# A change to a kernel

A Trainium2 kernel in raw Bass for eight cores. Each change is traced through the code before it is run; then its result is given, and at the end why.

## The inputs

The reference program's inputs, by name, type and shape, before any split over the cores:

~~~text
L0_attn_x: float32 [4, 2048, 2048]
L0_attn_Wq: float32 [2048, 1024]
L0_attn_Wk: float32 [2048, 1024]
L0_attn_Wkg1: float32 [2048, 16]
L0_attn_Wkg2: float32 [16, 1024]
L0_attn_bkg2: float32 [1024]
L0_attn_Wv: float32 [2048, 2048]
L0_attn_Wg: float32 [2048, 2048]
L0_attn_bg: float32 [2048]
L0_attn_Wo: float32 [2048, 2048]
L0_ffn_w_gate: float32 [8192, 2048]
L0_ffn_w_up: float32 [8192, 2048]
L0_ffn_w_down: float32 [2048, 8192]
~~~

## The kernel

This version passes the check below. Parts that the changes do not touch are left out, as marked.

~~~python
import contextlib
import numpy as np
import concourse.bass as bass
import concourse.mybir as mybir
from concourse.bass_utils import run_bass_kernel_spmd
F32 = mybir.dt.float32
BF16 = mybir.dt.bfloat16
FP16 = mybir.dt.float16
FP8 = mybir.dt.float8e4
I8T = mybir.dt.int8
AF = mybir.ActivationFunctionType
OP = mybir.AluOpType
AX = mybir.AxisListType
D = 2048
H = 8
DV = 256
CH = 128
TOK = 1024
NCH = TOK // CH
# ... lines 20 to 31 left out
    return np.ascontiguousarray(h, np.float32)
def tile_cols(w, m=128):
    di, no = w.shape
    t = w.reshape(di // 128, 128, no // m, m).transpose(2, 1, 0, 3)
    return np.ascontiguousarray(t.reshape(no // m * 128, di // 128 * m))
HS = 0.125
# ... lines 38 to 44 stand in the diff
    def __call__(self, instr, sem=None):
        sem = self.sem if sem is None else sem
        self.n[sem.name] = self.n.get(sem.name, 0) + 1
        self.last = (sem, self.n[sem.name])
        instr.then_inc(sem, 1)
        return self.last
# ... lines 51 to 66 left out
STEPS_GU = gate_up_order()
# ... lines 68 to 83 left out
        self.i, self.slot, self.what, self.step = i, i % RING, what, step
# ... lines 85 to 91 left out
def entry_table():
# ... lines 93 to 119 left out
    for eng in SUMS_ATT:
        add_sum(eng, (0, 1, 2))
    pe, dma, nd, sd = 0.0, 0.0, 0, None
    for s, (kind, oc, grps) in enumerate(STEPS_GU):
# ... lines 124 to 129 left out
        while n < len(grps) and s >= NS - 2:
# ... lines 131 to 133 left out
            elif sums_left["d"] and not sums_left["u"] and dma + JOB <= pe:
# ... lines 135 to 137 left out
            elif sd and not sums_left["d"] and s > sd + 3 and dma + JOB + COPY <= pe:
# ... lines 139 to 165 left out
ENTS, ENT_AT, JOBS = entry_table()
SUMS, FJOBS = JOBS[:len(SUMS_ATT)], JOBS[len(SUMS_ATT):]
def sums_done(kind, eng):
    return max([j.count for j in JOBS if j.entry is None and j.eng == eng and
# ... lines 170 to 259 left out
    return (u // 4, u % 4) if u < 8 else (2 + u % 2, (u - 8) // 2)
RU, B4, n_ru, n_b4 = {}, {}, 0, 0
for d in range(5):
    for c in range(NCH):
        us = [("v", d, c)] + ([("s", d, 0), ("s", d, 1)] if c == 1 else []) if d < 4 else []
        for u in us + ([("g", d - 1, c)] if d else []):
# ... lines 266 to 273 stand in the diff
    B4[("o", h, vh)] = n_b4
    n_b4 += 1
def pj(g, j):
    return 15 - j if g else j
def build():
    nc = bass.Bass("TRN2", target_bir_lowering=False)
    din = lambda name, shape: nc.dram_tensor(name, shape, F32, kind="ExternalInput").ap()
# ... lines 281 to 283 left out
    wk = din("wk", [2 * 128, 16 * 512])
# ... lines 285 to 295 left out
    c_f = din("c_f", [128, 272])
# ... lines 297 to 301 left out
    RA = lambda name, shape, dt: top.enter_context(nc.sbuf_tensor(name, shape, dt))
    SEM = lambda name: top.enter_context(nc.semaphore(name))
    hi_t = RA("hi_t", [128, 384], FP16)
    cf_t = RA("cf_t", [128, 272], F32)
# ... lines 306 to 313 left out
    rstdo = RA("rstdo", [128, 2 * NCH], F32)
# ... lines 315 to 326 left out
    idf_t, ones_t, bg_c = cf_t[:, 0:128], cf_t[:, 128:256], cf_t[:, 256:272]
# ... lines 328 to 332 left out
    KB = 1024
    O_X, O_R, O_P0, O_K, O_Q0, O_Q1 = 0, 32 * KB, 64 * KB, 96 * KB, 128 * KB, 144 * KB
    O_W, O_M = 160 * KB, 184 * KB
    assert BASE + O_M + 20 * KB <= nc.sbuf_usable_end
    def AT(name, shape, dt, off):
        return nc.alloc_sbuf_tensor_at(name, shape, dt, offset=BASE + off)
    P2 = [AT("P2_0", [128, 64, 512], FP16, O_P0), AT("P2_1", [128, 64, 512], FP16, O_X)]
    x_res = AT("x_res", [128, NCH, D], BF16, O_X)
    xq = [AT(f"xq{g}", [128, 16, 512], BF16, (O_Q0, O_Q1)[g]) for g in range(2)]
    wfb = [AT(f"wfb{i}", [128, D], F32, off) for i, off in enumerate(
        [O_W + 8 * KB * i for i in range(3)] + [O_X + 8 * KB * i for i in range(4)] + [O_M + 8 * KB])]
    tq = [AT(f"tq{i}", [128, 16, 128], FP8, O_M + 2 * KB * ((i - 2) % RING + (4 if i < 2 else 0)))
          for i in range(RING)]
    sig_scr = [AT(f"sig_scr{i}", [128, 512], FP16, O_M + (8 + i) * KB) for i in range(4)]
    bc_g = [AT(f"bc_g{i}", [128, 512], F32, O_M + (12 + 2 * i) * KB) for i in range(2)]
    wk_t = AT("wk_t", [128, 16, 1024], BF16, O_X)
    xT = AT("xT", [128, 16, 1024], BF16, O_R)
    Z = AT("Z", [128, H, 16, 128], BF16, O_P0)
    UL = AT("UL", [128, 256], FP16, O_P0)
    xh_pre = AT("xh_pre", [128, NCH, D], BF16, O_K)
    kp = AT("kp", [128, NCH, 1024], BF16, O_Q0)
    bk_tmp = AT("bk_tmp", [65, 1024], F32, O_Q0)
# ... lines 355 to 361 stand in the diff
    wkg1_t = AT("wkg1_t", [128, 16, 16], BF16, O_M + 18 * KB + 512)
    im_t = AT("im_t", [128, 256], BF16, O_M + 19 * KB)
    dl = AT("dl", [128, H * NCH], F32, O_M + 19 * KB + 512)
    bso = AT("bso", [128, 2 * NCH, 6], F32, O_M + 18 * KB)
    mvo = AT("mvo", [128, 2 * NCH, 2], F32, O_M + 18 * KB + 512)
    idb_t, mask_t = im_t[:, 0:128], im_t[:, 128:256]
    kq = AT("kq", [128, H, NCH, 2, CH], BF16, O_K)
    o_h = AT("o_h", [128, H, NCH, DV], FP16, O_K)
    wq_s = [AT(f"wq_s{i}", [128, 16, 128], BF16, O_Q0 + 4 * KB * i) for i in range(4)]
    gkln = AT("gkln", [128, 1024], FP16, O_Q1)
    gkc = AT("gkc", [128, NCH, CH], F32, O_Q1 + 2 * KB)
    e1 = AT("e1", [128, 1024], BF16, O_Q1 + 6 * KB)
    e3 = AT("e3", [128, 1024], BF16, O_Q1 + 8 * KB)
    rmask = AT("rmask", [128, NCH, CH], FP16, O_Q1 + 10 * KB)
    wv_s = [AT(f"wv_s{i}", [128, 16, 2 * DV], BF16, off)
            for i, off in enumerate((O_X, O_Q0 + 4 * KB, O_P0, O_X))]
    wg_s = [AT(f"wg_s{i}", [128, 16, DV], BF16, O_X + 16 * KB + 8 * KB * i) for i in range(2)]
    P_T = [AT(f"P_T{g}", [128, 16, 512], BF16, (O_Q0, O_Q1)[g]) for g in range(2)]
    v_p = AT("v_p", [128, NCH, 2 * DV], BF16, O_M)
    ketm = AT("ketm", [128, 2, 2, 2, CH], BF16, O_M + 8 * KB)
    amT = AT("amT", [128, 2, 2, 2, CH], BF16, O_M + 10 * KB)
    T_s = [AT(f"T_s{i}", [128, 2, DV], F32, O_M + (12 + 2 * i) * KB) for i in range(2)]
    S_b = [AT(f"S_b{i}", [128, 2, DV], BF16, O_M + (16 + i) * KB) for i in range(2)]
    wo_s = [AT(f"wo_s{b}", [128, 16, 512], BF16, O_P0 + 16 * KB * b) for b in (1, 0, 2, 3)]
    a_t = [AT(f"a_t{c}", [128, D], FP16, O_M + 4 * KB * c) for c in range(CPG)]
    ps = [top.enter_context(nc.psum_tensor(f"ps{i}", [128, 512], F32)) for i in range(8)]
    psb = [t[:].bitcast(BF16) for t in ps]
    psh = [t[:].bitcast(FP16) for t in ps]
# ... lines 390 to 392 left out
    SLOTS = [xT_q + xh, xT_q + xh] + [
        [quad(P2[g], q) for q in range(16)] + [quad(xq[g], q).bitcast(FP16) for q in range(4)]
        for g in range(2)]
    XQ_DST = [[quad(xq[g], q) for q in range(4)] for g in range(2)] + [
        [SLOTS[2 + g][XF[2 + g].idx[q]].bitcast(BF16) for q in range(16)] for g in range(2)]
    y_t = [[SLOTS[2 + g][XF[2 + g].free[c]] for c in range(CPG)] for g in range(2)]
    late = [SLOTS[2][XF[2].idx[q]] for q in range(16)]
    x1_t = [[late[g * 4 + c].bitcast(BF16) for c in range(CPG)] for g in range(2)]
    out_t = [[late[8 + 2 * c + h].bitcast(F32) for h in range(2)] for c in range(CPG)]
# ... lines 402 to 414 stand in the diff
    s_wq = [SEM(f"wq_loaded{i}") for i in range(4)]
    s_qm, s_qe, s_ked = SEM("q_mm"), SEM("q_decayed"), SEM("k_decayed")
    s_wv, s_wg = [SEM(f"wv_loaded{i}") for i in range(4)], [SEM(f"wg_loaded{i}") for i in range(2)]
    s_rm, s_re = SEM("proj_mm"), SEM("proj_evacuated")
    s_sig2 = SEM("gate_sigmoid")
    s_b4, s_b4e = SEM("bank4_mm"), SEM("bank4_copied")
    s_am, s_amk = SEM("a_mm"), SEM("a_masked")
    s_kv, s_tu, s_sb = SEM("kv_mm"), SEM("state_updated"), SEM("state_bf")
# ... lines 423 to 428 left out
    s_wab, s_wav = SEM("weight_abs"), SEM("weight_abs_vector")
# ... lines 430 to 467 left out
            return tern_d[i * 128:(i + 1) * 128, :]
        r = 2 * i + "gu".index(kind)
        return tern_gu[r * 128:(r + 1) * 128, :]
    def int8_tile(x, i):
        buf = SLOTS[x.n][x.A[i % 4 // 2]].bitcast(I8T)
# ... lines 473 to 478 stand in the diff
        c = x_chunk(n)
        return t1p[n % 2][0:16, :] if n < 8 else t1o[0:16, c * 128:(c + 1) * 128]
    def tensor_program(t):
        t.wait_ge(s_cst[0], 16 * 5)
        t.wait_ge(s_set, 2)
        def x_transposes(n):
            t.wait_ge(s_lx, n + 1)
            for half in range(2):
                u = 2 * n + half
                if u >= 2:
                    t.wait_ge(s_xte, u - 1)
                for i in range(8):
                    j = half * 8 + i
                    mm = t.transpose(out=psb[4 + half][:, i * 128:(i + 1) * 128],
                                     in_=xhat_dst(n)[:, j * 128:(j + 1) * 128], identity=idb_t)
                mm.then_inc(s_xtp, 1)
        def gate1(n):
            c = x_chunk(n)
            t.wait_ge(s_xte, 2 * n + 2)
            if n >= 1:
                t.wait_ge(s_t1c, n)
            for j in range(16):
                mm = t.matmul(out=ps[7][0:16, 0:128], lhsT=wkg1_t[:, j, :],
                              rhs=xT[:, j, c * 128:(c + 1) * 128], start=(j == 0), stop=(j == 15))
            mm.then_inc(s_t1m, 1)
# ... lines 504 to 511 left out
        def suffix(n, half):
            w = 2 * n + half
            t.wait_ge(s_gk, w + 1)
            t.matmul(out=ps[2 + half][:, 0:512], lhsT=UL[:, 0:128],
                     rhs=gk[n % 2][:, half * 512:(half + 1) * 512], start=(n == 0), stop=True,
                     skip_group_check=True).then_inc(s_um, 1)
        def suffix_rest(n, half):
            w = 2 * n + half
            t.wait_ge(s_dec, w + 1)
            t.matmul(out=ps[2 + half][:, 0:512], lhsT=UL[:, 128:256],
# ... lines 522 to 567 stand in the diff
                t.wait_ge(s_t1c, 16)
            else:
                t.wait_ge(s_gkl, h)
            for half in range(2):
                mm = t.matmul(out=ps[4 + half][:, 0:512], lhsT=wkg2_t[:, h * 128:(h + 1) * 128],
# ... lines 573 to 575 left out
        for m in range(16):
            h, half = m // 2, m % 2
            t.wait_ge(s_ke, m - 3) if m >= 4 else t.wait_ge(s_ze, 29 + m)
            for j in range(16):
                mm = t.matmul(out=ps[m % 4][:, 0:512], lhsT=wk_t[:, j, h * 128:(h + 1) * 128],
# ... lines 581 to 597 left out
        def bank_free(r):
            if r >= 3:
                t.wait_ge(s_re, r - 2)
            elif r == 0:
# ... lines 602 to 632 left out
        def block(e, r):
            n, b = 4 * e + r, B4[("k", e, r)]
            t.wait_ge(s_ked, 2 * e + 2)
            if n == 0:
                t.wait_ge(s_gkl, H)
            t.wait_ge(s_b4e, b)
# ... lines 639 to 645 left out
                for hh in range(2):
                    mm = t.matmul(out=ps[3][:, (2 * i + hh) * 128:(2 * i + hh + 1) * 128],
                                  lhsT=kq[:, 2 * e + hh, 2 * r + i, 0, :],
                                  rhs=kq[:, 2 * e + hh, 2 * r + i, 1, :], start=True, stop=True)
            mm.then_inc(s_am, 1)
# ... lines 651 to 659 stand in the diff
            n, r = 8 * e + c, 4 * e + c // 2
            t.wait_ge(s_re, RU[("v", e, c)] + 1)
            if c < 7:
                if 7 * e + c >= 1:
                    t.wait_ge(s_tu, 2 * (7 * e + c))
                t.wait_ge(s_b4e, B4[("k", e, c // 2)] + 1)
# ... lines 666 to 682 left out
        for d in range(5):
            e, f = d - 1, d - 2
            for c in range(NCH):
                if e >= 0 and not (d == 4 and c == 7):
                    chunk(e, c)
                if d < 4:
                    values(d, c)
                    if c == 1:
                        state0(d, 0)
# ... lines 692 to 701 stand in the diff
                    gates(e, c)
        def wo_part(G, u, js):
            cb, ci = wo_order(G, u)
            for j in js:
                mm = t.matmul(out=ps[u % 4][:, 0:512],
# ... lines 707 to 713 left out
            t.wait_ge(s_we, 16 * G + u - 3)
            wo_part(G, u, range(16))
        t.wait_ge(s_re, n_ru)
        t.wait_ge(s_amk, 16)
        t.wait_ge(s_b4e, B4[("o", 5, 1)] + 1)
# ... lines 719 to 724 stand in the diff
        t.wait_ge(s_b4e, n_b4)
        for ci in range(CPG):
            wo_part(0, ci, range(12, 16))
        def weight_sums(n):
            t.wait_ge(s_sr, n + 1)
            t.wait_ge(s_oe, 4 * NCH) if n == 0 else t.wait_ge(s_bcc, 4 if n == 1 or DOWN_FIRST else 5)
            t.matmul(out=ps[7][:, 0:1], lhsT=ones_t, rhs=sred[:, 0:1], start=True,
                     stop=True).then_inc(s_sm, 1)
        bank16 = psh[4:7]
        max16, bank7 = psh[7], ps[7]
        def prep_transposes(x, c):
            t.wait_ge(s_xh, x.n * CPG + c + 1)
            if x.n == 0 and c == 0:
                t.wait_ge(s_b4e, n_b4)
                t.wait_ge(s_tu, 7 * H)
                t.wait_ge(s_oe, 4 * NCH)
# ... lines 741 to 836 left out
        for step in range(WO0 + 4, 0):
            beside(step)
            wo_unit(step >= WO1, step - (WO1 if step >= WO1 else WO0))
        for step in range(NSTEP):
# ... lines 841 to 845 left out
    def vector_program(v):
        own = Own(v, own_v)
# ... lines 848 to 852 left out
        def x_stats(n):
            v.wait_ge(s_xin[n % 2], 16 * (n // 2 + 1))
            if n >= 1:
                own.wait()
            for i in range(4):
                own(v.bn_stats(out=bst[:, 0, 6 * i:6 * i + 6],
                               in_=xin[n % 2][:, i * 512:(i + 1) * 512]))
            own.wait()
            if n >= 2:
                v.wait_ge(s_lx, n - 1)
            own(v.bn_aggr(out=mvx[:, n % 2, :], in_=bst[:, 0, :]), s_lv)
        def x_norm(n):
            v.wait_ge(s_lr, n + 1)
            if n >= 10:
                v.wait_ge(s_xtp, 2 * (n - 1))
            v.tensor_scalar(out=xhat_dst(n), in0=xin[n % 2][:], scalar1=mvx[:, n % 2, 0:1],
                            scalar2=rstdx[:, n % 2:n % 2 + 1], op0=OP.subtract,
                            op1=OP.mult).then_inc(s_lx, 1)
        def t1_copy(n):
            v.wait_ge(s_t1m, n + 1)
            if 2 <= n < 8:
                v.wait_ge(s_zm, 2 * (n - 1))
# ... lines 875 to 884 stand in the diff
                job_loaded(v, j)
                own(v.tensor_reduce(out=scol[:, j.col:j.col + 1], in_=wfb[j.slot][:], axis=AX.X,
                                    op=OP.add, apply_absolute_value=True), s_wav)
        x_stats(0)
        x_norm(0)
        v.wait_ge(s_cst[0], 16 * 5)
# ... lines 891 to 915 stand in the diff
        own(v.memset(rmask[:, :, 0:1], 0.0))
        own.wait()
        def decay_scan(h):
            v.wait_ge(s_gkl, h + 1)
            if h >= 1:
                v.wait_ge(s_e, h)
            v.tensor_tensor_scan(out=gkc[:].rearrange("p c f -> p (c f)"),
                                 data0=rmask[:].rearrange("p c f -> p (c f)"), data1=gkln[:],
                                 initial=0.0, op0=OP.mult, op1=OP.add).then_inc(s_sc, 1)
        decay_scan(0)
        for h in range(H):
# ... lines 927 to 929 left out
            for half in range(2):
                m = 2 * h + half
                v.wait_ge(s_qm, m + 1)
                v.tensor_tensor(out=kq[:, h, 4 * half:4 * half + 4, 1, :],
# ... lines 934 to 936 left out
                                op=OP.mult).then_inc(s_qe, 1)
            v.wait_ge(s_ke, 2 * h + 2)
            v.tensor_tensor(out=kq[:, h, :, 0, :], in0=kq[:, h, :, 0, :],
                            in1=e3[:].rearrange("p (c f) -> p c f", c=NCH),
                            op=OP.mult).then_inc(s_ked, 1)
# ... lines 942 to 951 left out
        def gates(e, n):
            r, h, oc, half = RU[("g", e, n)], 2 * e + n // 4, n // 2 % 2, n % 2
            dst = P_T[half][:, pj(half, 2 * h + oc), :]
            v.wait_ge(s_sig2, 8 * e + n + 1)
            v.scalar_tensor_tensor(out=dst, in0=ps[r % 3][:, 0:512],
                                   scalar=bg_c[:, 2 * h + oc:2 * h + oc + 1], in1=dst, op0=OP.add,
                                   op1=OP.mult).then_inc(s_re, 1)
        def block(e, r):
            n = 4 * e + r
            v.wait_ge(s_b4, B4[("k", e, r)] + 1)
            v.tensor_copy(out=ketm[:, n % 2].rearrange("p c h f -> p (c h f)"),
                          in_=psb[4][:, 0:512]).then_inc(s_b4e, 1)
            v.wait_ge(s_am, n + 1)
            v.tensor_tensor(out=amT[:, n % 2].rearrange("p c h f -> p (c h) f"),
                            in0=ps[3][:, 0:512].rearrange("p (c f) -> p c f", c=4),
                            in1=mask_t[:, None, :].to_broadcast([128, 4, CH]),
                            op=OP.mult).then_inc(s_amk, 1)
        def state_bf(e, c):
# ... lines 970 to 974 left out
            for hh in range(2):
                own.need(tok_T.get((e % 2, hh)))
                src, dst, col = T_s[e % 2][:, hh, :], S_b[n % 2][:, hh, :], 8 * (2 * e + hh) + c - 1
                if c == 0:
                    i = v.tensor_copy(out=dst, in_=src)
                else:
                    i = v.tensor_scalar(out=dst, in0=src, scalar1=dl[:, col:col + 1], scalar2=None,
                                        op0=OP.mult, op1=OP.bypass)
                tok_S[e % 2, hh] = own(i, s_sb)
        def state(e, c):
            v.wait_ge(s_kv, 7 * e + c + 1)
            for hh in range(2):
# ... lines 987 to 990 left out
                else:
                    i = v.scalar_tensor_tensor(out=T, in0=T, scalar=dl[:, col:col + 1], in1=kv,
                                               op0=OP.mult, op1=OP.add)
                tok_T[e % 2, hh] = own(i, s_tu)
        def o_stats(e, c):
            v.wait_ge(s_oe, 8 * e + c + 1)
            for hh in range(2):
                own(v.bn_stats(out=bso[:, 2 * c + hh, :], in_=o_h[:, 2 * e + hh, c, :]))
        def o_aggr(e):
            own.wait()
            if e >= 1:
# ... lines 1002 to 1010 stand in the diff
                own(i, s_on if n == 2 * NCH - 1 else None)
        def gate_o(h, vh):
            v.wait_ge(s_b4, B4[("o", h, vh)] + 1)
# ... lines 1014 to 1020 stand in the diff
            for c in range(NCH):
                if e >= 0 and c < 7:
                    state(e, c)
                    state_bf(e, c + 1)
                if d < 4:
                    values(d, c)
                    if c == 1:
                        state0(d, 0)
# ... lines 1029 to 1038 stand in the diff
                    o_stats(f, 7)
                    o_aggr(f)
                if e >= 0:
# ... lines 1042 to 1052 stand in the diff
        def wo_stats(G, u):
            cb, ci = wo_order(G, u)
            v.wait_ge(s_we, 16 * G + u + 1)
            a = a_t[ci % 2 if G else ci]
            own(v.bn_stats(out=bstw[:, ci, 6 * cb:6 * cb + 6], in_=a[:, cb * 512:(cb + 1) * 512]))
            if cb == 3:
                own.wait()
                own(v.bn_aggr(out=mvw[:, ci, :], in_=bstw[:, ci, :]), s_av)
        def x1_sum(G, ci):
            a = a_t[ci % 2 if G else ci]
            v.wait_ge(s_ar, 4 * G + ci + 1)
            tok = own(v.tensor_scalar(out=a[:], in0=a[:], scalar1=mvw[:, ci, 0:1],
                                      scalar2=rstdw[:, ci:ci + 1], op0=OP.subtract, op1=OP.mult))
# ... lines 1066 to 1076 left out
        def weight_scales(n):
            col = slice(n, n + 1)
            v.wait_ge(s_sm, n + 1)
            own(v.tensor_scalar(out=s_col[:, col], in0=ps[7][:, 0:1], scalar1=1.0 / (D * I8),
                                scalar2=EPS, op0=OP.mult, op1=OP.max))
            own.wait()
            own(v.tensor_scalar(out=s127[:, col], in0=s_col[:, col], scalar1=1.0 / 127.0,
                                scalar2=None, op0=OP.mult, op1=OP.bypass))
            own(v.reciprocal(out=is_col[:, col], in_=s_col[:, col]), s_sc2)
        weight_sums(0)
        bank7, max16 = ps[7], psh[7]
        written = [{} for _ in XF]
        scaled = [None] * len(XF)
        def clamp(e):
            v.wait_ge(s_wsc, e.job.count)
            wait_slot(v, e)
            if e.i == 2:
                v.wait_ge(s_x1, NCH)
# ... lines 1095 to 1103 left out
        def xhat(x, c):
# ... lines 1105 to 1107 left out
            v.tensor_scalar(out=xh[c], in0=x_res[:, x.n * CPG + c, :], scalar1=mv[:, c, 0:1],
                            scalar2=rstd[:, c:c + 1], op0=OP.subtract,
                            op1=OP.mult).then_inc(s_xh, 1)
# ... lines 1111 to 1135 left out
        def diag(x, i, col):
            d = SLOTS[x.n][x.M if i else x.spare].bitcast(F32)[:, 512:1024]
            own.wait()
            for c in range(CPG):
                own(v.tensor_scalar(out=d[:, c * 128:(c + 1) * 128], in0=idf_t,
                                    scalar1=col[:, c:c + 1], scalar2=None, op0=OP.mult,
                                    op1=OP.bypass), s_dg if c == CPG - 1 else None)
        def columns(x):
# ... lines 1144 to 1148 left out
            if x.n < 2:
                own(v.tensor_scalar(out=am1[g][:], in0=amx[:], scalar1=CW2 / HS, scalar2=EPS,
                                    op0=OP.mult, op1=OP.max))
# ... lines 1152 to 1154 left out
                own(v.tensor_scalar(out=kcol[:], in0=kcol[:], scalar1=127.0 * CW2 / HS, scalar2=None,
                                    op0=OP.mult, op1=OP.bypass))
                diag(x, 0, kcol)
                own(v.tensor_scalar(out=gcol[:], in0=am1[g][:], scalar1=s127[:, 0:1], scalar2=None,
                                    op0=OP.mult, op1=OP.bypass))
                diag(x, 1, gcol)
            else:
                own(v.tensor_tensor(out=amx[:], in0=amx[:], in1=am1[g][:], op=OP.mult))
                own.wait()
                own(v.tensor_scalar(out=gcol[:], in0=amx[:], scalar1=CW8 / HS, scalar2=EPS,
                                    op0=OP.mult, op1=OP.max))
# ... lines 1166 to 1168 left out
                own(v.tensor_tensor(out=kcol[:], in0=kcol[:], in1=am1[g][:], op=OP.mult))
                own.wait()
                own(v.tensor_scalar(out=kcol[:], in0=kcol[:], scalar1=127.0 * CW8 / HS, scalar2=None,
                                    op0=OP.mult, op1=OP.bypass))
                diag(x, 0, kcol)
                own(v.tensor_scalar(out=deq8[g][:], in0=gcol[:], scalar1=s127[:, 2:3], scalar2=None,
                                    op0=OP.mult, op1=OP.bypass))
        def bcast_copy(x, i):
            v.wait_ge(s_bc, x.b_bc + i + 1)
            dst = bc_g[x.n][:] if i else SLOTS[x.n][x.spare].bitcast(F32)[:, 0:512]
            tok = own(v.tensor_copy(out=dst, in_=bank7[:, 0:512]), s_bcc)
            if i == 0:
                scaled[x.n] = tok
        def quantise(x, i):
# ... lines 1183 to 1187 left out
            v.tensor_tensor(out=int8_tile(x, i).rearrange("p (j f) -> p j f", j=4),
                            in0=S[x.idx[i]].rearrange("p (j f) -> p j f", j=4),
                            in1=k.unsqueeze(1).to_broadcast([128, 4, 512]),
                            op=OP.mult).then_inc(s_q8, 1)
# ... lines 1192 to 1200 left out
        def final_sum(g, c):
            v.wait_ge(s_fr, g + 1)
            tok = own(v.tensor_scalar(out=y_t[g][c], in0=y_t[g][c], scalar1=mv[:, c, 0:1],
                                      scalar2=rstd[:, c:c + 1], op0=OP.subtract, op1=OP.mult))
# ... lines 1205 to 1240 left out
        def silu(keep):
            while len(pending) > keep:
# ... lines 1243 to 1245 left out
                silu_at[0] = own(v.tensor_tensor(out=P, in0=P, in1=sig_scr[n % 4][:], op=OP.mult), s_sg)
        silu_at, n_gate = [None], [0]
        def gate_up(step):
            kind, oc, _ = STEPS_GU[step]
            if step == FIRST_C:
                v.wait_ge(s_x1s, 16)
                for slot in range(3, 7):
                    wait_job(v, [j for j in JOBS if j.slot == slot][-1])
            if step in (FIRST_UP, NGU - 1):
                silu(0)
            for k, g in UNITS[step]:
                P = P2[g][:, oc, :]
                v.wait_ge(s_gu, k + 1)
                if kind == "g":
                    tok = own(v.tensor_tensor(out=P, in0=ps[k % 4][:, 0:512], in1=bc_g[g][:],
                                              op=OP.mult), s_gue)
# ... lines 1262 to 1264 left out
                else:
                    own.need(silu_at[0])
                    own(v.scalar_tensor_tensor(out=P, in0=ps[k % 4][:, 0:512], scalar=s127[:, 1:2],
                                               in1=P, op0=OP.mult, op1=OP.mult), s_gue)
        for step in range(WO0, 0):
# ... lines 1270 to 1275 left out
            wo_stats(int(step >= WO1), step - (WO1 if step >= WO1 else WO0))
        for step in range(NSTEP):
# ... lines 1278 to 1297 left out
    def scalar_program(s):
        own = Own(s, own_a)
        s.wait_ge(s_set, 1)
        sums = iter([j for j in SUMS if j.eng == "a"])
        def weight_abs(j):
            job_loaded(s, j)
            w = wfb[j.slot][:]
            s.activation(out=w, in_=w, func=AF.Abs,
                         accum_out=scol[:, j.col:j.col + 1]).then_inc(s_wab, 1)
        def sum_some(n):
            for _, j in zip(range(n), sums):
                weight_abs(j)
        def x_rstd(n):
            s.wait_ge(s_lv, n + 1)
            if n >= 2:
                s.wait_ge(s_lx, n - 1)
            own(s.activation(out=rstdx[:, n % 2:n % 2 + 1], in_=mvx[:, n % 2, 1:2], func=AF.Ln,
                             bias=EPS))
            own.wait()
            own(s.activation(out=rstdx[:, n % 2:n % 2 + 1], in_=rstdx[:, n % 2:n % 2 + 1],
                             func=AF.Exp, scale=-0.5), s_lr)
        def x_transposed(n):
            c = x_chunk(n)
# ... lines 1321 to 1327 stand in the diff
        def gate_ln(n, half):
            w = 2 * n + half
            s.wait_ge(s_zm, w + 1)
            own(s.activation(out=ps[6][:, 0:512], in_=ps[6][:, 0:512], func=AF.Exp, scale=-1.0))
            own.wait()
            if n >= 2:
                s.wait_ge(s_lm, 2 * (n - 1))
            s.activation(out=gk[n % 2][:, half * 512:(half + 1) * 512], in_=ps[6][:, 0:512],
                         func=AF.Ln, bias=1.0).then_inc(s_gk, 1)
# ... lines 1337 to 1374 stand in the diff
            if h == 0:
                s.wait_ge(s_lx, 16)
            else:
                s.wait_ge(s_sc, h)
            for half in range(2):
                own(s.activation(out=ps[4 + half][:, 0:512], in_=ps[4 + half][:, 0:512],
                                 func=AF.Exp, scale=-1.0))
# ... lines 1382 to 1386 left out
        def decays(h):
# ... lines 1388 to 1391 left out
            own(s.activation(out=e1[:], in_=flat, func=AF.Exp, scale=-1.0 / 16.0))
            own(s.activation(out=e3[:], in_=flat, func=AF.Exp, scale=1.0 / 16.0, bias=-LN16))
            s.activation(out=dl[:, 8 * h:8 * h + 8], in_=gkc[:, :, CH - 1], func=AF.Exp,
                         scale=-1.0 / 16.0).then_inc(s_e, 1)
        for m in range(16):
            h, half = m // 2, m % 2
            s.wait_ge(s_km, m + 1)
            s.activation(out=kq[:, h, 4 * half:4 * half + 4, 0, :],
                         in_=ps[m % 4][:, 0:512].rearrange("p (c f) -> p c f", c=4),
                         func=AF.Copy).then_inc(s_ke, 1)
# ... lines 1402 to 1404 left out
            elif m % 2 and m > 1:
                sum_some(1)
        for h in range(H):
            if h < 7:
                gate_own(h + 1)
            sum_some(1)
            if h < 7:
                decays(h + 1)
        def o_copy(e, c):
            n = 8 * e + c
            s.wait_ge(s_om, n + 1)
            s.activation(out=o_h[:, 2 * e:2 * e + 2, c, :],
                         in_=ps[6 + n % 2][:, 0:512].rearrange("p (h f) -> p h f", h=2),
                         func=AF.Copy).then_inc(s_oe, 1)
        def gate_sig(e, n):
            r, h, oc, half = RU[("g", e, n)], 2 * e + n // 4, n // 2 % 2, n % 2
            s.wait_ge(s_rm, r + 1)
            if e == 0 and n == 0:
                s.wait_ge(s_ked, H)
# ... lines 1424 to 1426 left out
        def o_rstd(e):
# ... lines 1428 to 1430 left out
            own(s.activation(out=rstdo[:], in_=rstdo[:], func=AF.Exp, scale=-0.5), s_or)
        for d in range(5):
            e, f = d - 1, d - 2
            for c in range(NCH):
                if e >= 0 and not (d == 4 and c == 7):
                    o_copy(e, c)
                if f >= 0 and c == 1:
                    o_rstd(f)
                if d == 4 and c == 6:
# ... lines 1440 to 1446 stand in the diff
            s.wait_ge(s_wm, 16 * G + u + 1)
            if G and cb == 0:
                s.wait_ge(s_x1, (1, 2, CPG + 1, CPG + 2)[ci])
            s.activation(out=a_t[ci % 2 if G else ci][:, cb * 512:(cb + 1) * 512],
                         in_=ps[u % 4][:, 0:512], func=AF.Copy).then_inc(s_we, 1)
            if cb == 3:
                wo_rstd(4 * G + ci)
        def wo_rstd(n):
# ... lines 1455 to 1458 left out
            own(s.activation(out=rstdw[:, col], in_=rstdw[:, col], func=AF.Exp, scale=-0.5), s_ar)
        bank16 = psh[4:7]
        def scale(j):
# ... lines 1462 to 1465 left out
            s.activation(out=w.bitcast(I8T)[:, 0:D], in_=w, func=AF.Copy,
                         scale=is_col[:, m:m + 1]).then_inc(s_wsc, 1)
        def inv_std(sem):
            own(s.activation(out=rstd[:], in_=mv[:, :, 1], func=AF.Ln, bias=EPS))
            own.wait()
            own(s.activation(out=rstd[:], in_=rstd[:], func=AF.Exp, scale=-0.5), sem)
        def prep_rstd(x, c):
# ... lines 1473 to 1477 left out
            own(s.activation(out=rstd[:, c:c + 1], in_=rstd[:, c:c + 1], func=AF.Exp, scale=-0.5), s_pr)
        def transposed(x, c):
            for half in range(2):
                u = x.n * 24 + 2 * c + half
                s.wait_ge(s_hb, u + 1)
                s.activation(out=P2[1][:, 48 + half * 8:56 + half * 8, c * 128:(c + 1) * 128],
                             in_=bank16[u % 3].rearrange("p (j f) -> p j f", j=8),
                             func=AF.Copy).then_inc(s_hbe, 1)
        def hadamard_out(x, q):
            for jo in range(4):
                u = x.b_hb + 4 * q + jo
                s.wait_ge(s_hb, u + 1)
                s.activation(out=SLOTS[x.n][x.out[q]][:, jo * 512:(jo + 1) * 512],
                             in_=ps[4 + u % 3][:, 0:512], func=AF.Copy).then_inc(s_hbe, 1)
# ... lines 1492 to 1497 left out
        def widen(x, i):
            s.wait_ge(s_q8, x.b_q + i + 1)
            s.activation(out=XQ_DST[x.n][i], in_=int8_tile(x, i), func=AF.Copy).then_inc(s_xq, 1)
# ... lines 1501 to 1516 left out
                    if x.t_qc[i] == step:
                        widen(x, i)
        for step in range(WO0, 0):
            if step == -7:
                for j in jobs_of_step(-1):
# ... lines 1522 to 1528 stand in the diff
        for step in range(NSTEP):
            for j in jobs_of_step(step):
                scale(j) if j.entry else weight_abs(j)
            beside_first(step)
            if step < NGU:
# ... lines 1534 to 1541 left out
            else:
                d = step - NGU
                g, cb = d // 64, d // 16 % 4
                if d % 16 == 15:
                    for tok in range(CPG):
                        s.wait_ge(s_dnb, d // 16 * 4 + tok + 1)
                        s.activation(out=y_t[g][tok][:, cb * 512:(cb + 1) * 512],
                                     in_=ps[tok][:, 0:512], func=AF.Copy,
# ... lines 1550 to 1555 left out
        inv_std(s_fr)
    def gpsimd_program(p):
        p.dma_start(out=im_t[:], in_=c_bf).then_inc(s_cst[0], 16)
        p.dma_start(out=hi_t[:], in_=c_hf[:, 0:384]).then_inc(s_cst[0], 16)
        p.dma_start(out=wkg1_t[:], in_=wkg1.rearrange("p (j c) -> p j c", j=16)
# ... lines 1561 to 1571 stand in the diff
            p.dma_start(out=wq_s[h % 4][:], in_=wq[h * 128:(h + 1) * 128, :].rearrange(
                "p (j c) -> p j c", j=16)).then_inc(s_wq[h % 4], 16)
        def load_wv(d):
            p.dma_start(out=wv_s[d][:], in_=wv[d * 128:(d + 1) * 128, :].rearrange(
                "p (j c) -> p j c", j=16)).then_inc(s_wv[d], 16)
# ... lines 1577 to 1595 left out
        p.wait_ge(s_ked, H)
# ... lines 1597 to 1621 left out
        p.wait_ge(s_x1, NCH)
# ... lines 1623 to 1644 left out
    def sync_program(y):
        def load_x(n):
            c = x_chunk(n)
            if n >= 2:
                y.wait_ge(s_lx, n - 1)
            src = x_pre if n < 8 else x_own
            y.dma_start(out=xin[n % 2][:], in_=src[c * 128:(c + 1) * 128, :]
                        ).then_inc(s_xin[n % 2], 16)
        src = {"g": wgt, "u": wut, "d": wdt}
        seen = set()
        def load_job(j):
            if j.prev:
                wait_job(y, j.prev)
            if j.slot not in seen and 3 <= j.slot < 7:
                y.wait_ge(s_x1s, 16)
                y.wait_ge(s_xh, 8)
            if j.slot not in seen and j.slot == 7:
                y.wait_ge(s_gue, NUNIT)
                y.wait_ge(s_sg, 2 * 64)
            seen.add(j.slot)
# ... lines 1665 to 1685 stand in the diff
        for e in ENTS:
            if e.of is not None:
                wait_slot(y, e)
                y.wait_ge(s_st[e.of.slot], 16 * e.of.nstore)
                y.dma_start(out=tq[e.slot][:].rearrange("p j c -> p (j c)"), in_=copy_of(e.what)
                            ).then_inc(s_tl[e.slot], 16)
            while njob < len(JOBS) and JOBS[njob].pos <= e.i:
                load_job(JOBS[njob])
                njob += 1
# ... lines 1695 to 1703 left out
def stage_shared(inp):
# ... lines 1705 to 1708 left out
    after = (jj > ii).astype(np.float32)
# ... lines 1710 to 1714 left out
    return dict(
        wq=tile_cols(f(inp["L0_attn_Wq"])),
        wk=tile_cols(f(inp["L0_attn_Wk"]), 512),
# ... lines 1718 to 1731 left out
        c_f=np.concatenate([eye, np.ones((128, 128), np.float32),
# ... lines 1733 to 1750 left out
        seq, half = c // 2, c % 2
# ... lines 1752 to 1758 left out
        seq, half = c // 2, c % 2
        out[seq, half * TOK:(half + 1) * TOK, :] = res.results[c]["y"]
    return out
~~~

## The check

Each version is built for the chip and then run in the instruction-level simulator with its race detector on. The run must end, and the outputs must be finite and agree with the reference within bounds. A version can fail by a data race, a semaphore race, a deadlock, NaN or inf, wrong values, a read of memory that it has not written, or a refusal by the build. The simulator fills memory that was never written with NaN and refuses most reads of bytes that still belong to an earlier tile.

## Change 1, to the kernel above

~~~diff
--- before.py
+++ after.py
@@ -38,7 +38,7 @@
 WO0, WO1 = -32, -16
 NS = 32
 RING = 6
-SUMS_ATT = "av" * 8 + "vav" * 8 + "a" * 56
+SUMS_ATT = "av" * 5 + "vav" * 6 + "a" * (6 + 8 + 40 + 6)
 class Own:
     def __init__(self, h, sem):
         self.h, self.sem, self.n, self.last, self.met = h, sem, {}, None, {}
@@ -266,8 +266,8 @@
             RU[u] = n_ru
             n_ru += 1
         bs = [("k", d - 1, c // 2 + 1)] if d and c in (0, 2, 4) else []
-        bs += [("o", 2 * (d - 2) + (c - 2) // 2, c % 2)] if d >= 2 and 2 <= c <= 5 else []
-        for b in bs + ([("k", d, 0)] if d < 4 and c == 6 else []):
+        bs += [("k", d, 0)] if d < 4 and c == 6 else []
+        for b in bs + ([("o", 2 * (d - 2) + (c - 4) // 2, c % 2)] if d >= 2 and c >= 4 else []):
             B4[b] = n_b4
             n_b4 += 1
 for h, vh in ((6, 0), (6, 1), (7, 0), (7, 1)):
@@ -355,7 +355,8 @@
     xin = [AT(f"xin{i}", [128, D], F32, O_Q1 + 8 * KB * i) for i in range(2)]
     xho = [AT(f"xho{i}", [128, D], BF16, O_M + 4 * KB * i) for i in range(2)]
     gk = [AT(f"gk{i}", [128, 1024], FP16, O_M + (8 + 2 * i) * KB) for i in range(2)]
-    dec = [AT(f"dec{i}", [128, 512], BF16, O_M + (12 + i) * KB) for i in range(2)]
+    dec = [AT(f"dec{i}", [128, 512], BF16, O_P0 + (1 + i) * KB) for i in range(5)]
+    wk_f = [AT(f"wk_f{i}", [128, 4, 512], F32, O_P0 + 8 * KB * (i + 1)) for i in range(3)]
     t1o = AT("t1o", [65, 1024], BF16, O_M + 14 * KB)
     wkg2_t = AT("wkg2_t", [65, 1024], BF16, O_M + 16 * KB)
     t1p = [AT(f"t1p{i}", [65, 128], BF16, O_M + 18 * KB + 256 * i) for i in range(2)]
@@ -402,13 +403,13 @@
     own_v, own_a = SEM("own_vector"), SEM("own_scalar")
     s_cst, s_set = [SEM(f"consts{i}") for i in range(2)], SEM("setup_vector")
     s_xin = [SEM(f"x_loaded{i}") for i in range(2)]
-    s_wk = [SEM(f"wk_loaded{i}") for i in range(2)]
+    s_wkf, s_wk = [SEM(f"wk_loaded{i}") for i in range(3)], [SEM(f"wk_cast{i}") for i in range(2)]
     s_lv, s_lr, s_lx = SEM("ln_var"), SEM("ln_rstd"), SEM("ln_done")
     s_xtp, s_xte = SEM("x_transposed"), SEM("x_transposed_copied")
     s_t1m, s_t1c = SEM("t1_mm"), SEM("t1_copied")
     s_zm, s_gk = SEM("gk_mm"), SEM("gk_ready")
     s_um, s_dec, s_lm = SEM("suffix_mm"), SEM("decay_ready"), SEM("suffix_added")
-    s_kp, s_kpe = SEM("kpre_mm"), SEM("kpre_ready")
+    s_kp, s_kpe = [SEM(f"kpre_mm{i}") for i in range(2)], [SEM(f"kpre_ready{i}") for i in range(2)]
     s_zz, s_ze = SEM("state_xk_mm"), SEM("state_xk_copied")
     s_km, s_ke = SEM("k_mm"), SEM("k_copied")
     s_zo, s_gkl, s_sc, s_e = SEM("gk_own_mm"), SEM("gk_own_ln"), SEM("gk_scanned"), SEM("decays_ready")
@@ -473,6 +474,12 @@
         return buf[:, i % 2 * D:(i % 2 + 1) * D]
     def x_chunk(n):
         return 7 - n % 8
+    def dec_of(n, half):
+        return dec[2 + n % 3 if half else n % 2]
+    def cast_wk(op, h, i):
+        h.wait_ge(s_wkf[i % 3], 16 * (i // 3 + 1))
+        op(out=wk_t[:, i % 4 * 4:i % 4 * 4 + 4, i // 4 * 512:i // 4 * 512 + 512], in_=wk_f[i % 3][:]
+           ).then_inc(s_wk[i % 2], 1)
     def xhat_dst(n):
         return xh_pre[:, x_chunk(n), :] if n < 8 else xho[n % 2][:]
     def t1_dst(n):
@@ -522,46 +529,60 @@
                      rhs=gk[n % 2][:, half * 512:(half + 1) * 512], start=False, stop=True,
                      skip_group_check=True).then_inc(s_lm, 1)
         def k_prefix(n, half):
-            w, c = 2 * n + half, x_chunk(n)
+            c = x_chunk(n)
             if n == 0:
-                t.wait_ge(s_wk[half], 16 * 4)
-            if w >= 2:
-                t.wait_ge(s_kpe, w - 1)
+                t.wait_ge(s_wk[0], 2 * half + 2)
+                t.wait_ge(s_wk[1], 2 * half + 2)
+            if n >= 1:
+                t.wait_ge(s_kpe[half], n)
             for j in range(16):
                 mm = t.matmul(out=ps[half][:, 0:512], lhsT=xT[:, j, c * 128:(c + 1) * 128],
                               rhs=wk_t[:, j, half * 512:(half + 1) * 512], start=(j == 0),
                               stop=(j == 15))
-            mm.then_inc(s_kp, 1)
+            mm.then_inc(s_kp[half], 1)
         x_transposes(0)
         gate1(0)
+        x_transposes(1)
         gate2(0, 0)
+        gate1(1)
         gate2(0, 1)
+        suffix(0, 0)
+        suffix(0, 1)
         for n in range(8):
-            x_transposes(n + 1)
-            for half in range(2):
-                suffix(n, half)
-            k_prefix(n, 0)
-            gate1(n + 1)
-            k_prefix(n, 1)
+            x_transposes(n + 2)
             if n < 7:
                 gate2(n + 1, 0)
-                for half in range(2):
-                    suffix_rest(n, half)
+            k_prefix(n, 0)
+            if n < 7:
+                suffix_rest(n, 0)
+                suffix_rest(n, 1)
                 gate2(n + 1, 1)
-        t.wait_ge(s_kpe, 16)
+            gate1(n + 2)
+            if n >= 3:
+                k_prefix(n - 3, 1)
+            if n < 7:
+                suffix(n + 1, 0)
+                suffix(n + 1, 1)
+        for n in range(5, 8):
+            k_prefix(n, 1)
+        t.wait_ge(s_kpe[0], 8)
         t.wait_ge(s_dec, 16)
         for q in range(32):
             half, j = q // 16, q % 16
+            if q == 16:
+                t.wait_ge(s_kpe[1], 8)
             if q >= 4:
                 t.wait_ge(s_ze, q - 3)
+            elif q == 1:
+                t.wait_ge(s_kpe[1], 8)
             for c in range(NCH):
                 mm = t.matmul(out=ps[q % 4][:, 0:512], lhsT=xh_pre[:, c, j * 128:(j + 1) * 128],
                               rhs=kp[:, c, half * 512:(half + 1) * 512], start=(c == 0),
                               stop=(c == NCH - 1))
             mm.then_inc(s_zz, 1)
-            if q % 4 == 1 and q // 4 < 7:
-                x_transposes(9 + q // 4)
-            if q % 4 == 3 and q // 4 < 7:
+            if q % 4 == 1 and q // 4 < 6:
+                x_transposes(10 + q // 4)
+            if q % 4 == 0 and 1 <= q // 4 < 7:
                 gate1(9 + q // 4)
         def gate_own(h):
             if h == 0:
@@ -651,9 +672,9 @@
         def o_transposes(h, vh):
             b = B4[("o", h, vh)]
             t.wait_ge(s_on, h // 2 + 1)
-            t.wait_ge(s_b4e, b)
+            t.wait_ge(s_b4e, b - (h == 6 and vh == 1 or h == 7))
             for c in range(NCH):
-                mm = t.transpose(out=psh[4][:, c * 128:(c + 1) * 128],
+                mm = t.transpose(out=psh[4 + (h >= 6 and vh)][:, c * 128:(c + 1) * 128],
                                  in_=o_h[:, h, c, vh * 128:(vh + 1) * 128], identity=idh_t)
             mm.then_inc(s_b4, 1)
         def chunk(e, c):
@@ -692,10 +713,10 @@
                         state0(d, 1)
                 if e >= 0 and c in (0, 2, 4):
                     block(e, c // 2 + 1)
-                if f >= 0 and 2 <= c <= 5:
-                    o_transposes(2 * f + (c - 2) // 2, c % 2)
                 if d < 4 and c == 6:
                     block(d, 0)
+                if f >= 0 and c >= 4:
+                    o_transposes(2 * f + (c - 4) // 2, c % 2)
                 if e >= 0:
                     if d == 4 and c == 6:
                         chunk(e, 7)
@@ -719,6 +740,7 @@
         t.wait_ge(s_wo[0], 16)
         for ci in range(CPG):
             wo_part(0, ci, range(12))
+        t.wait_ge(s_tu, 7 * H)
         for h in (6, 7):
             o_transposes(h, 0)
             o_transposes(h, 1)
@@ -875,10 +897,10 @@
             v.tensor_copy(out=t1_dst(n), in_=ps[7][0:16, 0:128]).then_inc(s_t1c, 1)
         def k_decay(n, half):
             w, c = 2 * n + half, x_chunk(n)
-            v.wait_ge(s_kp, w + 1)
+            v.wait_ge(s_kp[half], n + 1)
             v.wait_ge(s_dec, w + 1)
             v.tensor_tensor(out=kp[:, c, half * 512:(half + 1) * 512], in0=ps[half][:, 0:512],
-                            in1=dec[half][:], op=OP.mult).then_inc(s_kpe, 1)
+                            in1=dec_of(n, half)[:], op=OP.mult).then_inc(s_kpe[half], 1)
         sums = iter([j for j in SUMS if j.eng == "v"])
         def weight_abs(n):
             for _, j in zip(range(n), sums):
@@ -891,25 +913,35 @@
         v.wait_ge(s_cst[1], 16 * 2)
         v.tensor_tensor(out=wkg2_t[64:65, :], in0=bk_tmp[64:65, :], in1=wkg2_t[64:65, :],
                         op=OP.subtract).then_inc(s_set, 1)
+        cast_wk(v.tensor_copy, v, 0)
         x_stats(1)
         t1_copy(0)
         x_norm(1)
+        cast_wk(v.tensor_copy, v, 2)
         x_stats(2)
+        t1_copy(1)
+        x_norm(2)
+        x_stats(3)
         for n in range(8):
-            x_norm(n + 2)
-            x_stats(n + 3)
-            t1_copy(n + 1)
+            x_norm(n + 3)
+            x_stats(n + 4)
             k_decay(n, 0)
-            k_decay(n, 1)
-            weight_abs(1)
-        for i in range(7):
-            if i + 10 < 16:
-                x_norm(i + 10)
+            t1_copy(n + 2)
+            if n >= 3:
+                k_decay(n - 3, 1)
+                weight_abs(1)
+            elif n < 2:
+                cast_wk(v.tensor_copy, v, 4 + 2 * n)
+        k_decay(5, 1)
+        k_decay(6, 1)
+        k_decay(7, 1)
+        for i in range(6):
             if i + 11 < 16:
-                x_stats(i + 11)
-            t1_copy(9 + i)
+                x_norm(i + 11)
+            if i + 12 < 16:
+                x_stats(i + 12)
+            t1_copy(10 + i)
             weight_abs(2)
-        weight_abs(2)
         v.wait_ge(s_lx, 16)
         own(v.memset(rmask[:], 1.0))
         own.wait()
@@ -1002,9 +1034,9 @@
                 v.wait_ge(s_on, e)
             for n in range(2 * NCH):
                 own(v.bn_aggr(out=mvo[:, n, :], in_=bso[:, n, :]), s_ov if n == 2 * NCH - 1 else None)
-        def o_norm(e):
+        def o_norm(e, part):
             v.wait_ge(s_or, e + 1)
-            for n in range(2 * NCH):
+            for n in range(NCH * part, NCH * part + NCH):
                 o = o_h[:, 2 * e + n % 2, n // 2, :]
                 i = v.tensor_scalar(out=o, in0=o, scalar1=mvo[:, n, 0:1],
                                     scalar2=rstdo[:, n:n + 1], op0=OP.subtract, op1=OP.mult)
@@ -1014,7 +1046,7 @@
             v.wait_ge(s_re, RU[("g", h // 2, 7)] + 1)
             for g in range(2):
                 dst = P_T[g][:, pj(g, 2 * h + vh), :]
-                own(v.tensor_tensor(out=dst, in0=psh[4][:, g * 512:(g + 1) * 512], in1=dst,
+                own(v.tensor_tensor(out=dst, in0=psh[4 + (h >= 6 and vh)][:, g * 512:(g + 1) * 512], in1=dst,
                                     op=OP.mult), s_b4e if g else None)
         for d in range(5):
             e, f = d - 1, d - 2
@@ -1029,10 +1061,10 @@
                         state0(d, 1)
                 if e >= 0 and c in (0, 2, 4):
                     block(e, c // 2 + 1)
-                if f >= 0 and 2 <= c <= 5:
-                    gate_o(2 * f + (c - 2) // 2, c % 2)
                 if d < 4 and c == 6:
                     block(d, 0)
+                if f >= 0 and c >= 4:
+                    gate_o(2 * f + (c - 4) // 2, c % 2)
                 if d < 4 and c == 7:
                     state_bf(d, 0)
                 if f >= 0 and c == 0:
@@ -1042,11 +1074,12 @@
                     gates(e, c)
                     if c >= 1:
                         o_stats(e, c - 1)
-                if f >= 0 and c == 1:
-                    o_norm(f)
+                if f >= 0 and c in (1, 2):
+                    o_norm(f, c - 1)
         o_stats(3, 7)
         o_aggr(3)
-        o_norm(3)
+        o_norm(3, 0)
+        o_norm(3, 1)
         for h in (6, 7):
             gate_o(h, 0)
             gate_o(h, 1)
@@ -1321,7 +1354,7 @@
             for half in range(2):
                 s.wait_ge(s_xtp, 2 * n + half + 1)
                 if n >= 8:
-                    s.wait_ge(s_kp, 2 * (n - 7))
+                    s.wait_ge(s_kp[1], n - 7)
                 s.activation(out=xT[:, half * 8:half * 8 + 8, c * 128:(c + 1) * 128],
                              in_=psb[4 + half].rearrange("p (j f) -> p j f", j=8),
                              func=AF.Copy).then_inc(s_xte, 1)
@@ -1337,38 +1370,54 @@
         def decay(n, half):
             w = 2 * n + half
             s.wait_ge(s_um, w + 1)
-            if n >= 1:
-                s.wait_ge(s_kpe, w - 1)
-            s.activation(out=dec[half][:], in_=ps[2 + half][:, 0:512], func=AF.Exp,
+            if half and n >= 3:
+                s.wait_ge(s_kpe[1], n - 2)
+            elif half == 0 and n >= 2:
+                s.wait_ge(s_kpe[0], n - 1)
+            s.activation(out=dec_of(n, half)[:], in_=ps[2 + half][:, 0:512], func=AF.Exp,
                          scale=-1.0 / 16.0, bias=-LN16).then_inc(s_dec, 1)
         own(s.activation(out=rstdx[:, 0:1], in_=cst_t[:, 1:2], func=AF.Ln, bias=EPS))
         own.wait()
+        def cast(out, in_):
+            return s.activation(out=out, in_=in_, func=AF.Copy)
         x_rstd(0)
+        cast_wk(cast, s, 1)
+        x_transposed(0)
         x_rstd(1)
-        x_transposed(0)
+        cast_wk(cast, s, 3)
+        x_transposed(1)
         gate_ln(0, 0)
         gate_ln(0, 1)
         x_rstd(2)
+        decay(0, 0)
+        decay(0, 1)
+        x_rstd(3)
         for n in range(8):
-            x_transposed(n + 1)
-            decay(n, 0)
-            decay(n, 1)
-            x_rstd(n + 3)
-            sum_some(1)
+            x_transposed(n + 2)
             if n < 7:
                 gate_ln(n + 1, 0)
+            x_rstd(n + 4)
+            if n < 2:
+                cast_wk(cast, s, 5 + 2 * n)
+            elif n >= 3:
+                sum_some(1)
+            if n < 7:
                 gate_ln(n + 1, 1)
+                decay(n + 1, 0)
+                decay(n + 1, 1)
         for q in range(32):
             half, j = q // 16, q % 16
-            if q % 4 == 1 and q // 4 < 5:
-                x_rstd(11 + q // 4)
+            if q % 4 == 1 and q // 4 < 4:
+                x_rstd(12 + q // 4)
             s.wait_ge(s_zz, q + 1)
+            if q == 0:
+                s.wait_ge(s_kpe[1], 8)
             s.activation(out=Z[:, 4 * half:4 * half + 4, j, :],
                          in_=ps[q % 4][:, 0:512].rearrange("p (h f) -> p h f", h=4),
                          func=AF.Copy).then_inc(s_ze, 1)
-            if q % 4 == 1 and q // 4 < 7:
-                x_transposed(9 + q // 4)
-            if q % 4 == 3:
+            if q % 4 == 1 and q // 4 < 6:
+                x_transposed(10 + q // 4)
+            if q % 4 == 3 and q // 4 < 6:
                 sum_some(1)
         def gate_own(h):
             s.wait_ge(s_zo, h + 1)
@@ -1440,7 +1489,7 @@
                     o_copy(e, 7)
                 if e >= 0:
                     gate_sig(e, c)
-                sum_some(c not in (3, 7) if 0 < d < 4 else c % 2 == 0)
+                sum_some((1, 2, 1, 1, 1, 2, 1, 0)[c] if 0 < d < 4 else 1 if d == 0 else c < 5)
         o_rstd(3)
         def wo_copy(G, u):
             cb, ci = wo_order(G, u)
@@ -1522,7 +1571,7 @@
                     scale(j)
             beside_first(step)
             wo_copy(int(step >= WO1), step - (WO1 if step >= WO1 else WO0))
-            if step < WO1:
+            if step < WO1 - 4 and step % 2:
                 sum_some(1)
             beside_last(step)
         n_gate = 0
@@ -1561,11 +1610,6 @@
                     ).then_inc(s_cst[0], 16)
         p.dma_start(out=UL[:], in_=c_hf[:, 384:640]).then_inc(s_cst[0], 16)
         p.dma_start(out=wkg2_t[:], in_=wkg2).then_inc(s_cst[0], 16)
-        for half in range(2):
-            for q in range(4):
-                p.dma_start(out=wk_t[:, 4 * q:4 * q + 4, half * 512:(half + 1) * 512],
-                            in_=wk[half * 128:(half + 1) * 128, q * 2048:(q + 1) * 2048].rearrange(
-                                "p (j n) -> p j n", j=4)).then_inc(s_wk[half], 16)
         def load_wq(h):
             if h >= 4:
                 p.wait_ge(s_qm, 2 * (h - 4) + 2)
@@ -1665,21 +1709,36 @@
             kind, i = j.what
             y.dma_start(out=wfb[j.slot][:], in_=src[kind][i * 128:(i + 1) * 128, :]
                         ).then_inc(s_wfl[j.slot], 16)
+        def load_wk(i):
+            if i >= 3:
+                y.wait_ge(s_wk[(i - 3) % 2], (i - 3) // 2 + 1)
+            y.dma_start(out=wk_f[i % 3][:], in_=wk[i // 4 * 128:i // 4 * 128 + 128,
+                                                  i % 4 * 2048:i % 4 * 2048 + 2048].rearrange(
+                "p (j n) -> p j n", j=4)).then_inc(s_wkf[i % 3], 16)
         load_x(0)
         y.dma_start(out=bk_tmp[64:65, :], in_=bkg2).then_inc(s_cst[1], 16)
+        y.dma_start(out=cf_t[:], in_=c_f).then_inc(s_cst[1], 16)
+        load_wk(0)
+        load_wk(1)
         load_x(1)
-        y.dma_start(out=cf_t[:], in_=c_f).then_inc(s_cst[1], 16)
+        load_wk(2)
         load_x(2)
+        load_wk(3)
         load_x(3)
+        for i in range(4, 8):
+            load_wk(i)
         njob = 0
-        for n in range(12):
-            if n < 8:
-                load_x(n + 4)
-            for _ in range(2 if n < 8 else 3):
+        for n in range(8):
+            load_x(n + 4)
+            for _ in range(2 if n >= 3 else 0):
                 load_job(JOBS[njob])
                 njob += 1
-            if n >= 8:
-                load_x(n + 4)
+        for n in range(12, 16):
+            load_job(JOBS[njob])
+            load_job(JOBS[njob + 1])
+            load_job(JOBS[njob + 2])
+            njob += 3
+            load_x(n)
         while njob < len(SUMS):
             load_job(JOBS[njob])
             njob += 1
~~~

### Trace

1. Hunks in order.
- SUMS_ATT: new job order and counts per engine.
- B4: ("k", d, 0) now comes before the "o" units at c = 6; the "o" units move to c = 4..7.
- Buffers: `dec` goes from 2 tiles at O_M+12K to 5 at O_P0+1K..6K; three new F32 `wk_f` tiles lie at O_P0+8K..32K.
- Semaphores: `s_wkf` x3, `s_wk` x2 now counts casts; `s_kp` and `s_kpe` split per half.
- Helpers `dec_of` and `cast_wk`.
- Tensor: `k_prefix` waits, a reordered prologue and prefix loop, waits at q = 1 and q = 16, last o_transposes on bank 5, and a `s_tu` wait.
- Vector: casts of even pieces, `x_norm`/`x_stats` one chunk further ahead, `o_norm` in two parts.
- Scalar: casts of odd pieces, `decay` waits, new loop order, Z wait at q = 0, sum counts.
- GpSimd: the casting wk DMAs are removed.
- Sync: `load_wk`, interleaved with `load_x`.

2. Job counts. SUMS_ATT gives v = 5 + 12 = 17. Vector consumes 1 each for n = 3..7 (5) and 2 x 6 (12), so 17. The a count is 5 + 6 + 60 = 71. Scalar takes 5 for n = 3..7, 6 in the q loop, then 8 in the gate_own loop. The d loop gives 8 + 3 x 9 + 5 = 40, and odd steps -31..-21 give 6. That leaves 6 for the m loop, matching the written 6 + 8 + 40 + 6. The m-loop condition is partly left out.

3. B4 order. At c = 6 tensor now runs `block(d, 0)` and then `o_transposes`; vector does the same with `gate_o`. The table appends in that order too, so the numbering agrees.

4. Space of `dec` and `wk_f`. UL is 256 x 2 = 512 bytes at O_P0. `dec` occupies 1K..6K and `wk_f` 8K..32K, each 4 x 512 x 4 = 8 KiB. Neither meets UL or the other, and all end at O_K = 96K. Can Z overwrite a live tile? Z q = 0 writes 256 bytes at 0, 4K, 8K and 12K. The one at 4K hits dec[3], read by `k_decay(7, 1)` because 2 + 7 % 3 = 3. Scalar has `if q == 0: s.wait_ge(s_kpe[1], 8)`, which closes it. For dec[0] and dec[1], tensor waits `s_kpe[0]` >= 8 before q = 0, and scalar follows through `s_zz`.

5. PSUM reuse by the Z matmuls: q = 0 on bank 0 follows `s_kpe[0]` >= 8. q = 1 on bank 1 has `elif q == 1: t.wait_ge(s_kpe[1], 8)`. q = 2 and 3 on banks 2 and 3 follow `s_dec` >= 16. No conflict.

6. Cast indices. Pieces i = 0..3 fill `wk_t` columns 0..511 and i = 4..7 fill 512..1023; DRAM rows `i // 4 * 128` and columns `i % 4 * 2048` match. `k_prefix(0, 0)` waits 2 and 2, meaning casts 0, 2 and 1, 3. `k_prefix(0, 1)` waits 4 and 4, all eight. The source is F32 and the staging tile F32, so the DMA from Sync makes no cast; the Trainium skill (DMA: Bandwidth & Descriptors) ties casting DMAs to GpSimd, and none is needed here.

7. Staging reuse. `load_wk(i)` for i >= 3 waits `s_wk[(i - 3) % 2]` >= (i - 3) // 2 + 1. By hand: load 3 waits s_wk[0] >= 1 (cast 0); load 4, s_wk[1] >= 1 (cast 1); load 5, s_wk[0] >= 2 (cast 2); load 6, s_wk[1] >= 2 (cast 3); load 7, s_wk[0] >= 3 (cast 4). Each slot has one DMA in flight, since cast i - 3 itself waited for load i - 3, so no two DMAs fill one count together.

8. Does the Sync queue always reach the x loads the other engines need? Its order is x0, bk, cf, wk0, wk1, x1, wk2, x2 (s_lx >= 1), wk3, x3 (s_lx >= 2), wk4, wk5, wk6, wk7, then `load_x(4)` (s_lx >= 3). A wait on this queue holds everything behind it.

9. Vector prologue against that order. x_stats(0), x_norm(0), setup, cast 0 (wk0 loaded), x_stats(1). `t1_copy(0)` needs gate1(0), which needs scalar's x_transposed(0) after cast 1; wk1 is loaded. Then x_norm(1) raises s_lx to 2, cast 2 raises s_wk[0] to 2, x_stats(2) has x2 available. t1_copy(1) follows x_transposed(1), after scalar's cast 3; wk3 needs only cast 0 and sits behind x2, which needs s_lx >= 1. Both hold. x_norm(2) brings s_lx to 3, x_stats(3) has x3. The prologue completes.

10. Vector loop, n = 0: `x_norm(n + 3)` is x_norm(3), needing x_rstd(3), which scalar issues before its loop. Next `x_stats(n + 4)` is x_stats(4): `v.wait_ge(s_xin[n % 2], 16 * (n // 2 + 1))` gives s_xin[0] >= 48. x0 and x2 have supplied 32; the other 16 come only from `load_x(4)`.

11. Where is `load_x(4)`? It comes after `for i in range(4, 8): load_wk(i)`. wk4 passes on cast 1, wk5 on cast 2, wk6 on cast 3. wk7 needs s_wk[0] >= 3. The incrementers of s_wk[0] are the even casts: 0 and 2 in the prologue, and 4 and 6 from `elif n < 2: cast_wk(v.tensor_copy, v, 4 + 2 * n)`. For cast 4 that call stands at the end of loop trip n = 0, after x_stats(4), `k_decay(0, 0)` and t1_copy(2).

12. Can another engine supply the third increment? Scalar casts 1, 3, 5, 7 only, all to s_wk[1]; the GpSimd loads that raised s_wk are removed. The old Sync order had no cast waits between x loads. So Vector holds at x_stats(4) for `load_x(4)`, Sync holds before wk7 for cast 4, and cast 4 stands behind x_stats(4) on Vector. The cycle depends on no timing.

13. Remaining places: dec slot reuse waits s_kpe[0] >= n - 1 with two slots and s_kpe[1] >= n - 2 with three; both match. The last gate transposes alternate banks 4 and 5, with `s_tu` >= 7 * H before bank 5 is touched.

14. Before the cycle, is there an earlier fault? Prologue accesses are covered: mvx[1] is rewritten by x_stats(3) only after s_lx >= 2, and xin[1] is reloaded for x3 after s_lx >= 2. Nothing printed races or reads unwritten bytes first. The forecast is a certain deadlock in the first loop trip.

Verdict before the run: it deadlocks (chance of passing: 2 in 100).

### Result

The version deadlocked.

~~~text
DeadlockException: Deadlock detected!
simulate(): machine quiescent with 5 timeline(s) still parked — deadlock:
  Core 0: SP waits for DVE, DVE waits for SP.
  Core 0: SP is stuck at I-19039 (EventSemaphore, just before kernel.py:1715): wk_cast0 (Sem110) is 2 and must be >= 3. DVE I-12332 (TensorCopy, kernel.py:481) would add 1, but comes 16 instructions after I-12316, where DVE is stuck; 1 more instruction would add to it.
  Core 0: DVE is stuck at I-12316 (EventSemaphore, just before kernel.py:880): x_loaded0 (Sem105) is 32 and must be >= 48. SP I-19042 (DMACopy, kernel.py:1695) would add 16, but comes 3 instructions after I-19039, where SP is stuck; 5 more instructions would add to it.
  Core 0: PL is stuck at I-18672 (EventSemaphore, just before kernel.py:1616): state_xk_mm (Sem128) is 0 and must be >= 32. PE I-894 (Matmult, kernel.py:579) would add 1, but comes 610 instructions after I-284, where PE is stuck; 31 more instructions would add to it.
  Core 0: PE is stuck at I-284 (EventSemaphore, just before kernel.py:522): gk_ready (Sem120) is 3 and must be >= 4. ACT I-16045 (Activation, kernel.py:1368) would add 1, but comes 10 instructions after I-16035, where ACT is stuck; 12 more instructions would add to it.
  Core 0: ACT is stuck at I-16035 (EventSemaphore, just before kernel.py:1347): ln_var (Sem112) is 4 and must be >= 5. DVE I-12324 (BNStatsAggregate, kernel.py:885) would add 1, but comes 8 instructions after I-12316, where DVE is stuck; 11 more instructions would add to it.
~~~

## Trying a fix

Steps 10 to 12 hold: `wk_cast0` 2 of 3 is wk7 awaiting cast 4; `x_loaded0` 32 of 48 is `load_x(4)` behind it. A like cycle follows: `decay(3, 1)` awaits `k_prefix(0, 1)`, behind `suffix_rest(3, 1)`, which awaits that decay. A fourth half-1 slot breaks it.

~~~diff
--- before.py
+++ after.py
@@ -356,5 +356,5 @@
     xho = [AT(f"xho{i}", [128, D], BF16, O_M + 4 * KB * i) for i in range(2)]
     gk = [AT(f"gk{i}", [128, 1024], FP16, O_M + (8 + 2 * i) * KB) for i in range(2)]
-    dec = [AT(f"dec{i}", [128, 512], BF16, O_P0 + (1 + i) * KB) for i in range(5)]
+    dec = [AT(f"dec{i}", [128, 512], BF16, O_P0 + (1 + i) * KB) for i in range(6)]
     wk_f = [AT(f"wk_f{i}", [128, 4, 512], F32, O_P0 + 8 * KB * (i + 1)) for i in range(3)]
     t1o = AT("t1o", [65, 1024], BF16, O_M + 14 * KB)
@@ -476,5 +476,5 @@
         return 7 - n % 8
     def dec_of(n, half):
-        return dec[2 + n % 3 if half else n % 2]
+        return dec[2 + n % 4 if half else n % 2]
     def cast_wk(op, h, i):
         h.wait_ge(s_wkf[i % 3], 16 * (i // 3 + 1))
@@ -1371,6 +1371,6 @@
             w = 2 * n + half
             s.wait_ge(s_um, w + 1)
-            if half and n >= 3:
-                s.wait_ge(s_kpe[1], n - 2)
+            if half and n >= 4:
+                s.wait_ge(s_kpe[1], n - 3)
             elif half == 0 and n >= 2:
                 s.wait_ge(s_kpe[0], n - 1)
@@ -1726,9 +1726,11 @@
         load_wk(3)
         load_x(3)
-        for i in range(4, 8):
+        for i in range(4, 7):
             load_wk(i)
         njob = 0
         for n in range(8):
             load_x(n + 4)
+            if n == 0:
+                load_wk(7)
             for _ in range(2 if n >= 3 else 0):
                 load_job(JOBS[njob])
~~~

`load_x(4)` needs only `x_norm(2)`, so cast 4 can run and release wk7; x5 is needed one trip later. With four slots, `decay(4, 1)` waits for `k_decay(0, 1)`, whose matmul needs only `decay(3, 1)`. The sixth tile ends at 7K, below `wk_f`, and Z still waits for all eight `s_kpe[1]` counts. The remaining risk is in the reordered attention part, whose waits are partly left out. Chance of passing: 80 in 100.

The patched version passed the check.

The run confirms that the patched version ends with right values and no reported race; it was not run on a chip. The patch cures the fault: `load_x(4)` no longer stands behind the wait of wk7, and the staged casts and deferred matmuls stay. It gives up 1 KiB for the sixth `dec` tile. Both mends ran together, so the run alone does not prove the slot hunk; the cycle that it removes was read from the code. The two uses of "needs only" before the run are too narrow: `load_x(4)` also stands behind wk4 to wk6, which wait for casts 1 to 3, and `k_prefix(0, 1)` also waits for all eight casts. None of these stands behind `x_stats(4)` or `decay(4, 1)` in a way that closes a cycle.

## Why change 1 failed

The rule comes from the code and the message: a wait holds everything behind it on its queue, so a load may not wait for a cast that stands behind a use of a later load of the same queue. Before the change, the weight loads ran on the GpSimd queue without waits for casts, and Sync was free to go on to the next x load.

The second cycle has its own rule: the write into a reused slot may not wait for a use that is reached only after an instruction that waits for that same write. Here that instruction is `suffix_rest(3, 1)`: it does not read `dec`, but it waits for `s_dec`, because `decay(3, 1)` must have read the PSUM bank that it adds to. Before the change `k_prefix(n, 1)` ran in trip n, ahead of `suffix_rest`, so the count was always within reach. Both cycles are in the program's own waits, so a chip would hang too (not run).

The trace in hindsight. The forecast of a deadlock in the first loop trip was right. Steps 10 to 12 decided it, and they hold against the message.

Step 13 is incomplete: its match of slots and counts is true of slot reuse, but the order of the tensor queue was not followed there. With three slots, the count that `decay(3, 1)` asks for comes only after `k_prefix(0, 1)`, which stands behind `suffix_rest(3, 1)`, and that waits for `decay(3, 1)` itself. No run showed that cycle, since the first one stops the program earlier; the patched version does not have it.

The 6 for the m loop in step 2 rested on left-out lines. The failing run did not reach the later job counts; the patched version ran through them and ended with right values.

To carry over. When staged loads with slot-reuse waits are put into a queue that also feeds other data, or a consumer is deferred by some trips, run each queue by hand and check that the increment each wait needs is not issued behind something that the wait itself holds. Go on past the first cycle: a slot count that matches its wait can still close another one.
